# A change to a kernel

A Trainium2 kernel in raw Bass. Each change is traced through the code before it is run; then its result is given, and at the end why.

## The inputs

The reference program's inputs, by name, type and shape:

~~~text
x: float32 [3327, 256]
adj: float32 [3327, 3327]
L0_gnn_W1: float32 [64, 256]
L0_gnn_W2: float32 [64, 64]
L0_gnn_W3: float32 [64, 256]
L0_gnn_U1: float32 [2, 256, 256]
L0_gnn_U2: float32 [2, 256, 256]
L0_gnn_ln_g: float32 [256]
L0_gnn_ln_b: float32 [256]
L0_ffn_gamma: float32 [256]
L0_ffn_beta: float32 [256]
L0_ffn_Wr: float32 [256, 8]
L0_ffn_br: float32 [8]
L0_ffn_W1: float32 [8, 256, 512]
L0_ffn_b1: float32 [8, 512]
L0_ffn_W2: float32 [8, 512, 256]
L0_ffn_b2: float32 [8, 256]
~~~

## The kernel

This version passes the check below. Parts that the changes do not touch are left out, as marked.

~~~python
import concourse.bass as bass
from concourse import mybir
from contextlib import ExitStack
F32 = mybir.dt.float32
I32 = mybir.dt.int32
ALU = mybir.AluOpType
AX = mybir.AxisListType
ACT = mybir.ActivationFunctionType
P = 128
N = 3327
T = -(-N // P)
NP = T * P
LAST = N - (T - 1) * P
D = 256
DK = D // P
DA = 64
TOP_P = 0.9
EPS = 1e-5
CH = 512
# ... lines 20 to 26 stand in the diff
GROUPS = [(g, min(4, T - g)) for g in range(0, T, 4)]
# ... lines 28 to 43 stand in the diff
        gnn = ctx.enter_context(ExitStack())
        def sb(name, shape, dt=F32):
            return gnn.enter_context(nc.sbuf_tensor(name, shape, dt))
        def sb2(name, shape, dt=F32):
            return ctx.enter_context(nc.sbuf_tensor(name, shape, dt))
        def pb(name, cols=512):
            return ctx.enter_context(nc.psum_tensor(name, [P, cols], F32))
        def sem(name):
            return ctx.enter_context(nc.semaphore(name))
        h_dram = nc.dram_tensor("h_dram", (P, T, D), F32, kind="Internal").ap()
        X0 = sb("X0", [P, T, D + 1])
        Xf1 = sb("Xf1", [P, T, D + 1])
        Xa1 = sb("Xa1", [P, T, D])
        QK = sb("QK", [P, NP])
        QKn = sb("QKn", [P, NP])
        ident = sb("ident", [P, P])
        WqkT = sb("WqkT", [P, DK, P])
        W1 = sb("W1", [DA, D])
        W2T = sb("W2T", [DA, DA])
        U1T = sb("U1T", [P, 2, DK, D])
        U2T = sb("U2T", [P, 2, DK, D])
        qw = sb("qw", [DA, 2, P])
        xw = sb("xw", [P, 2, 2, D])
        xT = sb("xT", [P, 4, P])
        hb = sb("hb", [P, 2, D])
        stat = sb("stat", [P, T, 6])
        mv = sb("mv", [P, T, 2])
        rstd = sb("rstd", [P, T])
        banks = [pb(f"bank{i}") for i in range(8)]
        psL = banks[0:2]
        psT = banks[2:4]
        psR = banks[4:6]
        psA = banks[6]
        psM = banks[7]
        x_in, w_in, st_ok, sq_ok, id0, id1 = (sem(n) for n in ("x_in", "w_in", "st_ok", "sq_ok", "id0", "id1"))
        wq_ps, wq_ok, xn_ok, xt_ps, xt_ok, qk_ps, qk_ok, c1 = (sem(n) for n in (
            "wq_ps", "wq_ok", "xn_ok", "xt_ps", "xt_ok", "qk_ps", "qk_ok", "c1"))
        xall = Xf1[:, :, 0:D]
        with nc.Block() as block:
            @block.sync
            def _(sp):
# ... lines 85 to 87 left out
                sp.dma_start(WqkT[:, :, 0:DA], a["W3T"].rearrange("(k p) n -> p k n", p=P)).then_inc(w_in, 16)
                sp.dma_start(U1T[:, :, :, :], a["U1T"].rearrange("s (k p) n -> p s k n", p=P)).then_inc(w_in, 16)
                sp.dma_start(U2T[:, :, :, :], a["U2T"].rearrange("s (k p) n -> p s k n", p=P)).then_inc(w_in, 16)
                sp.wait_ge(w_in, 80)
            @block.gpsimd
            def _(pool):
                pool.memset(ident[:, :], 0.0).then_inc(id0, 1)
                pool.wait_ge(id0, 1)
                pool.affine_select(out=ident[:, :], in_=ident[:, :], compare_op=ALU.not_equal, fill=1.0,
                                   base=0, pattern=[[-1, P]], channel_multiplier=1).then_inc(id1, 1)
            @block.vector
            def _(dve):
# ... lines 100 to 109 left out
                dve.tensor_scalar(rstd[:, :], mv[:, :, 1], EPS, None, ALU.add).then_inc(st_ok, 1)
                dve.wait_ge(sq_ok, 1)
                dve.reciprocal(rstd[:, :], rstd[:, :]).then_inc(c1, 1)
                dve.wait_ge(wq_ps, 1)
                dve.tensor_copy(WqkT[:, :, DA:P], psM[:, 0:P].rearrange("p (k n) -> p k n", k=DK)).then_inc(wq_ok, 1)
                dve.wait_ge(c1, 3)
                for t in range(T):
                    dve.tensor_scalar(X0[:, t, 0:D], xall[:, t, :], mv[:, t, 0:1], rstd[:, t:t + 1],
                                      ALU.subtract, ALU.mult).then_inc(xn_ok, 1)
# ... lines 119 to 121 left out
            def _(act):
                act.wait_ge(st_ok, 1)
                act.activation(rstd[:, :], rstd[:, :], ACT.Sqrt).then_inc(sq_ok, 1)
                for t in range(T):
                    act.wait_ge(xt_ps, t + 1)
                    if t >= 1:
                        act.wait_ge(qk_ps, t)
                    act.copy(xT[:, 0:DK, :], psT[t % 2][:, 0:D].rearrange("p (k n) -> p k n", k=DK)).then_inc(xt_ok, 1)
                    act.wait_ge(qk_ps, t + 1)
                    act.copy(QK[:, t * P:(t + 1) * P], psL[t % 2][:, 0:P]).then_inc(qk_ok, 1)
            @block.tensor
            def _(pe):
                pe.wait_ge(w_in, 80)
                for k in range(DK):
                    last = pe.matmul(psM[:, k * DA:(k + 1) * DA], W1[:, k * P:(k + 1) * P], W2T[:, :],
                                     start=True, stop=True)
                last.then_inc(wq_ps, 1)
                pe.wait_ge(id1, 1)
                pe.wait_ge(wq_ok, 1)
                for t in range(T):
                    pe.wait_ge(xn_ok, t + 1)
                    if t >= 2:
                        pe.wait_ge(xt_ok, t - 1)
                    for k in range(DK):
                        last = pe.transpose(psT[t % 2][:, k * P:(k + 1) * P], X0[:, t, k * P:(k + 1) * P], ident[:, :])
                    last.then_inc(xt_ps, 1)
                    pe.wait_ge(xt_ok, t + 1)
                    if t >= 2:
                        pe.wait_ge(qk_ok, t - 1)
                    for k in range(DK):
                        last = pe.matmul(psL[t % 2][:, 0:P], WqkT[:, k, :], xT[:, k, :], start=(k == 0), stop=(k == DK - 1))
                    last.then_inc(qk_ps, 1)
        L = sb("L", [P, NP])
        E = sb("E", [P, 2, NP])
        M = sb("M", [P, NP])
        adj = sb("adj", [P, 2, HALF, P])
        AT = sb("AT", [P, 2, 4, P])
        CL = sb("CL", [P, 2, NC8])
        CE = sb("CE", [P, 2, NC8])
        U = sb("U", [P, WIN])
        cum = sb("cum", [P, WIN])
        wv = sb("wv", [P, WIN])
        ones = sb("ones", [P, WIN])
        nm = sb("nm", [P, 2])
        S = sb("S", [P, 2])
        st = sb("st", [P, 4])
        new = sb("new", [P, 4])
# ... lines 169 to 175 stand in the diff
        flT = sb("flT", [P, 32])
        fr = sb("fr", [P, 1])
        fg = sb("fg", [1, 4])
        open_i = sb("open_i", [1, 1], I32)
        sinv = sb("sinv", [P, 2])
        rinv = sb("rinv", [P, 1])
        hx = sb("hx", [P, 2, D])
        def step(s):
            Xf, Xa = (X0, X0) if s == 0 else (Xf1, Xa1)
            qk = QK if s == 0 else QKn
# ... lines 186 to 195 stand in the diff
                @block.sync
                def _(sp):
                    for h in range(2):
                        sp.dma_start(adj[:, h, :, :], a["adjT"][0, :, h * HALF:(h + 1) * HALF, :]).then_inc(adj_in[h], 16)
                    with sp.Fori(1, T) as i:
                        for h in range(2):
                            free = sp.snap(i * 2 - 1 + h)
                            src = a["adjT"][bass.ds(i, 1), :, h * HALF:(h + 1) * HALF, :]
                            sp.wait_ge(adj_used, free)
                            sp.dma_start(adj[:, h, :, :], src.rearrange("a p j n -> p (a j) n")).then_inc(adj_in[h], 16)
                @block.gpsimd
                def _(pool):
                    def put(i, p):
                        dst = h_dram[:, bass.ds(i, 1), :]
                        pool.wait_ge(h_ok, i + 1)
                        pool.dma_start(dst, hb[:, p:p + 1, :]).then_inc(h_out, 16)
                    if s == 0:
                        with pool.Fori(0, T // 2) as m:
                            put(m * 2, 0)
                            put(m * 2 + 1, 1)
                    else:
                        for p in range(2):
                            pool.dma_start(hx[:, p:p + 1, :], h_dram[:, p:p + 1, :]).then_inc(hx_in[p], 16)
                        with pool.Fori(0, T // 2 - 1) as m:
                            for p in range(2):
                                put(m * 2 + p, p)
                                pool.dma_start(hx[:, p:p + 1, :], h_dram[:, bass.ds(m * 2 + 2 + p, 1), :]).then_inc(hx_in[p], 16)
                        put(T - 2, 0)
                        put(T - 1, 1)
# ... lines 225 to 241 stand in the diff
                                jt = h * HALF + j
# ... lines 243 to 320 stand in the diff
                    def link(ins):
                        n[0] += 1
                        ins.then_inc(ch, 1)
                        dve.wait_ge(ch, n[0])
# ... lines 325 to 356 stand in the diff
                        link(dve.transpose(flT[:, :], fl[:, :]))
                        link(dve.tensor_reduce(fr[:, :], flT[:, :], AX.X, ALU.max))
                        for q in range(4):
                            last = dve.tensor_copy(fg[0:1, q:q + 1], fr[32 * q:32 * q + 1, :])
                        link(last)
# ... lines 362 to 427 stand in the diff
                            dve.tensor_tensor(E[:, p, :], E[:, p, :], M[:, :], ALU.subtract).then_inc(a_ok, 1)
                        with dve.Else():
# ... lines 430 to 441 stand in the diff
                        if s == 0:
# ... lines 443 to 467 stand in the diff
        xr = sb2("xr", [P, T, D])
        xn = sb2("xn", [P, T, D])
        xnT = sb2("xnT", [P, DK, NP])
        W1e = sb2("W1e", [P, DK, E8, HID])
        W2e = sb2("W2e", [P, HC, E8, D])
        b1T = sb2("b1T", [P, E8, HC])
        b2s = sb2("b2s", [E8, D])
        vec = sb2("vec", [P, 4, D])
        wr = sb2("wr", [P, DK, E8])
        brs = sb2("brs", [P, E8])
        idn = sb2("idn", [P, P])
        stat2 = sb2("stat2", [P, T, 6])
        mv2 = sb2("mv2", [P, T, 2])
        r1 = sb2("r1", [P, T])
        r2 = sb2("r2", [P, T])
        rl = sb2("rl", [P, T, E8])
        top = sb2("top", [P, T, E8])
        wf = sb2("wf", [P, T, E8])
        den = sb2("den", [P, T])
        wT = sb2("wT", [E8, T, P])
        (f_h, f_x, f_w, f_v, f_c, f_sq, f_sqd, f_xn, f_tp, f_te, f_rp, f_rl, f_ex, f_wf, f_wtp, f_wte, f_bp, f_be, i0, i1) = (
            sem(f"f_{k}") for k in range(20))
        with nc.Block() as block:
            @block.sync
            def _(sp):
                sp.dma_start(xn[:, :, :], h_dram).then_inc(f_h, 16)
                sp.dma_start(xr[:, :, :], a["x"].rearrange("(t p) d -> p t d", p=P)).then_inc(f_x, 16)
                sp.dma_start(vec[:, :, :], a["vec"]).then_inc(f_v, 16)
                sp.dma_start(wr[:, :, :], a["Wr"].rearrange("(k p) e -> p k e", p=P)).then_inc(f_v, 16)
                sp.dma_start(brs[:, :], a["br"]).then_inc(f_v, 16)
                sp.dma_start(b2s[:, :], a["b2"]).then_inc(f_v, 16)
                sp.dma_start(b1T[:, :, :], a["b1T"]).then_inc(f_v, 16)
                sp.dma_start(W1e[:, :, :, :], a["W1e"]).then_inc(f_w, 16)
                sp.dma_start(W2e[:, :, :, :], a["W2e"]).then_inc(f_w, 16)
                sp.wait_ge(f_w, 32)
            @block.gpsimd
            def _(pool):
                pool.memset(idn[:, :], 0.0).then_inc(i0, 1)
                pool.wait_ge(i0, 1)
# ... lines 507 to 509 left out
            def _(dve):
                n = [0]
                q = [0]
                def link(ins):
                    n[0] += 1
                    ins.then_inc(f_c, 1)
                    dve.wait_ge(f_c, n[0])
# ... lines 517 to 525 left out
                def rsqrt(r, var):
                    q[0] += 1
                    dve.tensor_scalar(r[:, :], var, EPS, None, ALU.add).then_inc(f_sq, 1)
                    dve.wait_ge(f_sqd, q[0])
                    link(dve.reciprocal(r[:, :], r[:, :]))
                def centre(dst, src, r):
                    for t in range(T):
                        last = dve.tensor_scalar(dst[:, t, :], src[:, t, :], mv2[:, t, 0:1], r[:, t:t + 1],
                                                 ALU.subtract, ALU.mult)
# ... lines 535 to 540 left out
                link(dve.tensor_tensor(xn[:, :, :], xn[:, :, :], over_tiles(0), ALU.mult))
                link(dve.tensor_tensor(xn[:, :, :], xn[:, :, :], over_tiles(1), ALU.add))
                dve.wait_ge(f_x, 16)
                link(dve.tensor_tensor(xr[:, :, :], xr[:, :, :], xn[:, :, :], ALU.add))
                moments(xr)
                rsqrt(r1, mv2[:, :, 1])
                link(dve.tensor_tensor(r2[:, :], r1[:, :], r1[:, :], ALU.mult))
                link(dve.tensor_tensor(r2[:, :], r2[:, :], mv2[:, :, 1], ALU.mult))
                rsqrt(r2, r2[:, :])
                link(dve.tensor_tensor(r1[:, :], r1[:, :], r2[:, :], ALU.mult))
                centre(xn, xr, r1)
                link(dve.tensor_tensor(xn[:, :, :], xn[:, :, :], over_tiles(2), ALU.mult))
                dve.tensor_tensor(xn[:, :, :], xn[:, :, :], over_tiles(3), ALU.add).then_inc(f_xn, 1)
                dve.wait_ge(f_rp, 1)
                link(dve.tensor_tensor(rl[:, :, :], banks[4][:, 0:T * E8].rearrange("p (t e) -> p t e", e=E8),
                                       brs[:, :].rearrange("p (a e) -> p a e", a=1).to_broadcast([P, T, E8]), ALU.add))
# ... lines 557 to 559 left out
                link(dve.tensor_tensor(wf[:, :, :], rl[:, :, :], top[:, :, 0:1].to_broadcast([P, T, E8]), ALU.subtract))
                dve.tensor_tensor(rl[:, :, :], rl[:, :, :], top[:, :, 1:2].to_broadcast([P, T, E8]), ALU.is_ge).then_inc(f_rl, 1)
                dve.wait_ge(f_rl, 1)
                dve.wait_ge(f_ex, 1)
                link(dve.tensor_tensor(wf[:, :, :], wf[:, :, :], rl[:, :, :], ALU.mult))
                link(dve.tensor_reduce(den[:, :], wf[:, :, :], AX.X, ALU.add))
                link(dve.reciprocal(den[:, :], den[:, :]))
                dve.tensor_tensor(wf[:, :, :], wf[:, :, :], den[:, :].rearrange("p (t a) -> p t a", a=1).to_broadcast([P, T, E8]),
                                  ALU.mult).then_inc(f_wf, 1)
                for t in range(T):
                    dve.wait_ge(f_bp, t + 1)
                    dve.tensor_tensor(xr[:, t, :], banks[6 + t % 2][:, 0:D], xr[:, t, :], ALU.add).then_inc(f_be, 1)
                dve.wait_ge(f_be, T)
            @block.scalar
            def _(act):
                for k, r in enumerate((r1, r1, r2)):
                    act.wait_ge(f_sq, k + 1)
                    act.activation(r[:, :], r[:, :], ACT.Sqrt).then_inc(f_sqd, 1)
                for g in range(T // 2):
                    act.wait_ge(f_tp, g + 1)
                    act.copy(xnT[:, :, g * 2 * P:(g + 1) * 2 * P],
                             banks[g % 4][:, :].rearrange("p (k n) -> p k n", k=DK)).then_inc(f_te, 1)
                act.wait_ge(f_rl, 1)
                act.activation(wf[:, :, :], wf[:, :, :], ACT.Exp).then_inc(f_ex, 1)
                for t in range(T):
                    act.wait_ge(f_wtp, t + 1)
                    act.copy(wT[:, t, :], banks[5][0:E8, (t % 4) * P:(t % 4 + 1) * P]).then_inc(f_wte, 1)
            @block.tensor
            def _(pe):
                pe.wait_ge(i1, 1)
                pe.wait_ge(f_xn, 1)
                for g in range(T // 2):
                    if g >= 4:
                        pe.wait_ge(f_te, g - 3)
                    for k in range(DK):
# ... lines 595 to 598 left out
                for t in range(T):
                    pe.wait_ge(f_te, t // 2 + 1)
                    for k in range(DK):
                        last = pe.matmul(banks[4][:, t * E8:(t + 1) * E8], xnT[:, k, t * P:(t + 1) * P], wr[:, k, :],
                                         start=(k == 0), stop=(k == DK - 1))
# ... lines 604 to 619 left out
        with nc.Block() as block:
            @block.tensor
            def _(pe):
                def up(m, e):
                    k8 = m * E8 + e
                    if not (isinstance(m, int) and e < 2):
                        pe.wait_ge(g_ok, k8 - 1)
                    for c in range(HC):
                        for k in range(DK):
                            last = pe.matmul(banks[2 * (e % 2) + c // 2][:, (c % 2) * 2 * P:(c % 2 + 1) * 2 * P],
                                             W1e[:, k, e, c * P:(c + 1) * P], xnT[:, k, bass.ds(m * 2 * P, 2 * P)],
                                             start=(k == 0), stop=(k == DK - 1))
                    last.then_inc(h_psd, 1)
                def down(m, e):
                    k8 = m * E8 + e
                    pe.wait_ge(g_ok, k8 + 1)
                    if not (isinstance(m, int) and e < 2):
# ... lines 637 to 649 left out
                with pe.Fori(1, NB) as m:
                    pair(m)
            @block.scalar
            def _(act):
                def pair(m):
                    for e in range(E8):
                        k8 = m * E8 + e
                        act.wait_ge(h_psd, k8 + 1)
                        if not (isinstance(m, int) and e < 2):
                            act.wait_ge(y_psd, k8 - 1)
                        for c in range(HC):
                            last = act.activation(G[:, e % 2, c, :], banks[2 * (e % 2) + c // 2][:, (c % 2) * 2 * P:(c % 2 + 1) * 2 * P],
                                                  ACT.Gelu, bias=b1T[:, e, c:c + 1])
                        last.then_inc(g_ok, 1)
                pair(0)
                with act.Fori(1, NB) as m:
                    pair(m)
            @block.vector
            def _(dve):
                ws = wfs
                def pair(m):
                    dve.tensor_copy(ws[:, :, :], wf[:, bass.ds(m * 2, 2), :])
                    dve.tensor_copy(acc[:, :, :], xr[:, bass.ds(m * 2, 2), :]).then_inc(xc, 1)
                    dve.wait_ge(xc, m + 1)
                    for e in range(E8):
                        k8 = m * E8 + e
                        dve.wait_ge(y_psd, k8 + 1)
                        for u in range(2):
                            dst = acc[:, u, :]
                            last = dve.scalar_tensor_tensor(dst, banks[4 + e % 2][:, u * D:(u + 1) * D], ws[:, u, e:e + 1],
                                                            acc[:, u, :], ALU.mult, ALU.add)
# ... lines 681 to 686 left out
                    if not (isinstance(m, int)):
# ... lines 688 to 691 left out
                with dve.Fori(1, NB) as m:
                    pair(m)
            @block.sync
            def _(sp):
                with sp.Fori(0, NB - 1) as m:
                    r0 = sp.snap(m * 2 * P)
                    sp.wait_ge(ob_ok, m + 1)
                    sp.dma_start(out[bass.ds(r0, 2 * P), :].rearrange("(u p) d -> p u d", u=2), ob[:, 0, :, :]).then_inc(o_done0, 16)
                sp.wait_ge(ob_ok, NB)
                sp.dma_start(out[(NB - 1) * 2 * P:(NB - 1) * 2 * P + P, :], ob[:, 0, 0, :]).then_inc(o_done0, 16)
                sp.dma_start(out[(NB - 1) * 2 * P + P:N, :], ob[0:LAST, 0, 1, :]).then_inc(o_done0, 16)
                sp.wait_ge(o_done0, 16 * (NB + 1))
_OUT = ((N, D), "float32")
def kernel(**inputs):
# ... lines 706 to 710 left out
    x = np.zeros((NP, D), np.float32)
    x[:N] = g["x"]
    adjp = np.zeros((NP, NP), np.float32)
    adjp[:N, :N] = g["adj"]
    lay = {
# ... lines 716 to 720 left out
        "U1T": g["L0_gnn_U1"].transpose(0, 2, 1),
        "U2T": g["L0_gnn_U2"].transpose(0, 2, 1),
# ... lines 723 to 725 left out
        "W1e": g["L0_ffn_W1"].reshape(E8, DK, P, HID).transpose(2, 1, 0, 3),
# ... lines 727 to 740 left out
~~~

## The check

Each version is built for the chip and then run in the instruction-level simulator with its race detector on. The run must end, and the outputs must be finite and agree with the reference within bounds. A version can fail by a data race, a semaphore race, a deadlock, NaN or inf, wrong values, a read of memory that it has not written, or a refusal by the build. The simulator fills memory that was never written with NaN and refuses most reads of bytes that still belong to an earlier tile. The race detector takes semaphore waits and drains, with what follows from them, as order. Queue order serves between TensorE's matmuls and transposes, except in the row-tile case below; on another engine it does not order a compute instruction's write after an earlier compute instruction's read, whatever the distance. It also counts as data races, when nothing orders them, two engines on one PSUM bank and 32-partition quadrant, reads included; two matmuls from different row tiles of one tiling mode into one bank and quadrant; and two Pool instructions in which different Q7 cores both read or both write the same 16 partitions, the cores being counted from each operand's start partition. A wait on an engine's compute instruction covers its earlier compute instructions. Most reads of SBUF or PSUM bytes last written under another tensor's name are refused, padding included.

## Change 1, to the kernel above

~~~diff
--- before.py
+++ after.py
@@ -20,7 +20,9 @@
 CHUNKS = [(c, min(CH, NP - c)) for c in range(0, NP, CH)]
 G8 = 8
 NC8 = T * G8
-WIN = 32
+WIN0 = 32
+WIN = 64
+AIM = 0.4 * WIN
 LN16 = 2.772588722239781
 MAGIC = 12582912.0
 HALF = T // 2
@@ -28,16 +30,19 @@
 E8 = 8
 HID = 512
 HC = HID // P
-def loop_pairs(eng, front, back):
-    front(0, 0)
-    front(1, 1)
-    back(0, 0)
-    with eng.Fori(0, T // 2 - 1) as m:
-        front(m * 2 + 2, 0)
-        back(m * 2 + 1, 1)
-        front(m * 2 + 3, 1)
-        back(m * 2 + 2, 0)
-    back(T - 1, 1)
+def run_turns(eng, turn):
+    for k in range(-2, 2):
+        turn(k, k % 2)
+    with eng.Fori(0, T // 2 - 2) as m:
+        turn(m * 2 + 2, 0)
+        turn(m * 2 + 3, 1)
+    for k in range(T - 2, T + 2):
+        turn(k, k % 2)
+def there(i):
+    return not isinstance(i, int) or 0 <= i < T
+def reach(eng, semaphore, value):
+    if not isinstance(value, int) or value > 0:
+        eng.wait_ge(semaphore, value)
 def build(nc, a, out):
     ctx = ExitStack()
     with ctx:
@@ -169,7 +174,7 @@
         und = sb("und", [P, 4], I32)
         hiF = sb("hiF", [P, 2])
         tF = sb("tF", [P, 2])
-        lo = sb("lo", [P, 1])
+        loF = sb("loF", [P, 2])
         sm = sb("sm", [P, 16])
         gei = sb("gei", [P, 2], I32)
         fl = sb("fl", [P, 32])
@@ -186,10 +191,10 @@
             adj_in = [sem(f"adj_in{h}_{s}") for h in range(2)]
             hx_in = [sem(f"hx_in{h}_{s}") for h in range(2)]
             (adj_used, qw_ok, lg_ps, lg_ev, cl_ok, e_ok, a_ok, t_ps,
-             t_ev, at_used, xw_ok, xt_ps, xt_ok, z_ps, h_ok, h_out, qn_ok, ch) = (
+             t_ev, at_used, xw_ok, xt_ps, xt_ok, z_ps, h_ok, h_out, ce_ok, ch) = (
                 sem(f"{name}_{s}") for name in (
                     "adj_used", "qw_ok", "lg_ps", "lg_ev", "cl_ok", "e_ok", "a_ok", "t_ps",
-                    "t_ev", "at_used", "xw_ok", "xt_ps", "xt_ok", "z_ps", "h_ok", "h_out", "qn_ok", "ch"))
+                    "t_ev", "at_used", "xw_ok", "xt_ps", "xt_ok", "z_ps", "h_ok", "h_out", "ce_ok", "ch"))
             NCH = len(CHUNKS)
             NG = len(GROUPS)
             with nc.Block() as block:
@@ -225,17 +230,47 @@
                     pool.wait_ge(h_out, 16 * T)
                 @block.tensor
                 def _(pe):
-                    def front(i, p):
-                        pe.wait_ge(qw_ok, i + 1)
-                        for c, (c0, w) in enumerate(CHUNKS):
-                            if not isinstance(i, int):
-                                pe.wait_ge(lg_ev, i * NCH + c - 1)
-                            elif i * NCH + c - 1 > 0:
-                                pe.wait_ge(lg_ev, i * NCH + c - 1)
-                            pe.matmul(psL[(i_par(p) * NCH + c) % 2][:, 0:w], qw[:, p, :], qk[0:DA, c0:c0 + w],
-                                      start=True, stop=True).then_inc(lg_ps, 1)
-                        if not isinstance(i, int) or i >= 2:
-                            pe.wait_ge(xw_ok, i - 1)
+                    def turned(i, p, g):
+                        g0, n = GROUPS[g]
+                        reach(pe, t_ev, i * NG + g - 1)
+                        for y in range(n):
+                            last = pe.transpose(psT[(p * NG + g) % 2][:, y * P:(y + 1) * P],
+                                                E[:, p, (g0 + y) * P:(g0 + y + 1) * P], ident[:, :])
+                        last.then_inc(t_ps, 1)
+                    def attend(i, p, between):
+                        pe.wait_ge(a_ok, i + 1)
+                        turned(i, p, 0)
+                        for g, (g0, n) in enumerate(GROUPS):
+                            if g + 1 < NG:
+                                turned(i, p, g + 1)
+                            if g == 1:
+                                between()
+                            pe.wait_ge(t_ev, i * NG + g + 1)
+                            if g == 0:
+                                reach(pe, xw_ok, i)
+                            for y in range(n):
+                                jt = g0 + y
+                                last = pe.matmul(psA[:, 0:D], AT[:, (p * NG + g) % 2, y, :], Xa[:, jt, 0:D],
+                                                 start=(jt == 0), stop=(jt == T - 1))
+                            last.then_inc(at_used, 1)
+                    def post_turn(i, p):
+                        pe.wait_ge(xw_ok, i + 1)
+                        reach(pe, h_ok, i)
+                        for y in range(4):
+                            last = pe.transpose(psM[:, y * P:(y + 1) * P], xw[:, p, y // 2, (y % 2) * P:(y % 2 + 1) * P],
+                                                ident[:, :])
+                        last.then_inc(xt_ps, 1)
+                    def post_products(i):
+                        pe.wait_ge(xt_ok, i + 1)
+                        for y in range(4):
+                            w = U1T if y < 2 else U2T
+                            last = pe.matmul(psM[:, 0:D], xT[:, y, :], w[:, s, y % 2, :], start=(y == 0), stop=(y == 3))
+                        if s == 0:
+                            for k in range(DK):
+                                last = pe.matmul(psM[:, D:D + P], WqkT[:, k, :], xT[:, 2 + k, :], start=(k == 0), stop=(k == 1))
+                        last.then_inc(z_ps, 1)
+                    def diffuse(i, p):
+                        reach(pe, xw_ok, i - 1)
                         for h in range(2):
                             pe.wait_ge(adj_in[h], i * 16 + 16)
                             for j in range(HALF):
@@ -243,78 +278,63 @@
                                 last = pe.matmul(psR[p][:, 0:D + 1], adj[:, h, j, :], Xf[:, jt, :],
                                                  start=(jt == 0), stop=(jt == T - 1))
                             last.then_inc(adj_used, 1)
-                    def turn(i, p, g):
-                        g0, n = GROUPS[g]
-                        if not isinstance(i, int) or i * NG + g - 1 > 0:
-                            pe.wait_ge(t_ev, i * NG + g - 1)
-                        for y in range(n):
-                            last = pe.transpose(psT[(i_par(p) * NG + g) % 2][:, y * P:(y + 1) * P],
-                                                E[:, p, (g0 + y) * P:(g0 + y + 1) * P], ident[:, :])
-                        last.then_inc(t_ps, 1)
-                    def back(i, p):
-                        pe.wait_ge(a_ok, i + 1)
-                        turn(i, p, 0)
-                        for g, (g0, n) in enumerate(GROUPS):
-                            if g + 1 < NG:
-                                turn(i, p, g + 1)
-                            if g + 2 == NG:
-                                last_turn = True
-                            pe.wait_ge(t_ev, i * NG + g + 1)
-                            if g == 0 and (not isinstance(i, int) or i >= 1):
-                                pe.wait_ge(h_ok, i)
-                            for y in range(n):
-                                jt = g0 + y
-                                last = pe.matmul(psA[:, 0:D], AT[:, (i_par(p) * NG + g) % 2, y, :], Xa[:, jt, 0:D],
-                                                 start=(jt == 0), stop=(jt == T - 1))
-                            last.then_inc(at_used, 1)
-                        pe.wait_ge(xw_ok, i + 1)
-                        if s == 0 and (not isinstance(i, int) or i >= 1):
-                            pe.wait_ge(qn_ok, i)
-                        for y in range(4):
-                            last = pe.transpose(psM[:, y * P:(y + 1) * P], xw[:, p, y // 2, (y % 2) * P:(y % 2 + 1) * P],
-                                                ident[:, :])
-                        last.then_inc(xt_ps, 1)
-                        pe.wait_ge(xt_ok, i + 1)
-                        for y in range(4):
-                            w = U1T if y < 2 else U2T
-                            last = pe.matmul(psA[:, D:2 * D], xT[:, y, :], w[:, s, y % 2, :], start=(y == 0), stop=(y == 3))
-                        if s == 0:
-                            for k in range(DK):
-                                last = pe.matmul(psM[:, 0:P], WqkT[:, k, :], xT[:, 2 + k, :], start=(k == 0), stop=(k == 1))
-                        last.then_inc(z_ps, 1)
-                    loop_pairs(pe, front, back)
+                    def logits(i, p):
+                        pe.wait_ge(qw_ok, i + 1)
+                        for c, (c0, w) in enumerate(CHUNKS):
+                            reach(pe, lg_ev, i * NCH + c - 1)
+                            pe.matmul(psL[(p * NCH + c) % 2][:, 0:w], qw[:, p, :], qk[0:DA, c0:c0 + w],
+                                      start=True, stop=True).then_inc(lg_ps, 1)
+                    def turn(k, p):
+                        if there(k - 2):
+                            post_turn(k - 2, p)
+                        if there(k - 1):
+                            attend(k - 1, 1 - p, lambda: post_products(k - 2) if there(k - 2) else None)
+                        elif there(k - 2):
+                            post_products(k - 2)
+                        if there(k):
+                            diffuse(k, p)
+                        if there(k + 2):
+                            logits(k + 2, p)
+                    run_turns(pe, turn)
                 @block.scalar
                 def _(act):
-                    def queries(i, p):
+                    def candidates(i, p):
+                        act.wait_ge(cl_ok, i + 1)
+                        act.activation(CE[:, p, :], CL[:, p, :], ACT.Exp, bias=nm[:, p:p + 1]).then_inc(ce_ok, 1)
+                    def exponentials(i, p):
+                        reach(act, t_ps, (i - 1) * NG)
+                        act.activation(E[:, p, 0:N], L[:, 0:N], ACT.Exp, bias=nm[:, p:p + 1],
+                                       accum_out=S[:, p:p + 1]).then_inc(e_ok, 1)
+                    def take_logits(i, p):
                         act.copy(qw[:, p, :], qk[DA:P, bass.ds(i * P, P)]).then_inc(qw_ok, 1)
-                    def front(i, p):
-                        queries(i, p)
+                        if there(i - 1):
+                            act.wait_ge(e_ok, i)
                         for c, (c0, w) in enumerate(CHUNKS):
                             act.wait_ge(lg_ps, i * NCH + c + 1)
-                            act.copy(L[:, c0:c0 + w], psL[(i_par(p) * NCH + c) % 2][:, 0:w]).then_inc(lg_ev, 1)
-                        act.wait_ge(cl_ok, i + 1)
-                        act.activation(CE[:, p, :], CL[:, p, :], ACT.Exp, bias=nm[:, p:p + 1])
-                        if not isinstance(i, int) or i >= 2:
-                            act.wait_ge(t_ps, (i - 1) * NG)
-                        act.activation(E[:, p, 0:N], L[:, 0:N], ACT.Exp, bias=nm[:, p:p + 1],
-                                       accum_out=S[:, p:p + 1]).then_inc(e_ok, 1)
-                    def back(i, p):
-                        for g, (g0, n) in enumerate(GROUPS):
-                            act.wait_ge(t_ps, i * NG + g + 1)
-                            if not isinstance(i, int) or i * NG + g - 1 > 0:
-                                act.wait_ge(at_used, i * NG + g - 1)
-                            gb = (i_par(p) * NG + g) % 2
-                            act.copy(AT[:, gb, 0:n, :], psT[gb][:, 0:n * P].rearrange("p (y n) -> p y n", y=n)).then_inc(t_ev, 1)
+                            act.copy(L[:, c0:c0 + w], psL[(p * NCH + c) % 2][:, 0:w]).then_inc(lg_ev, 1)
+                    def take_turned(i, p, g):
+                        g0, n = GROUPS[g]
+                        gb = (p * NG + g) % 2
+                        act.wait_ge(t_ps, i * NG + g + 1)
+                        reach(act, at_used, i * NG + g - 1)
+                        act.copy(AT[:, gb, 0:n, :], psT[gb][:, 0:n * P].rearrange("p (y n) -> p y n", y=n)).then_inc(t_ev, 1)
+                    def take_rows(i):
                         act.wait_ge(xt_ps, i + 1)
-                        if not isinstance(i, int) or i >= 1:
-                            act.wait_ge(z_ps, i)
+                        reach(act, z_ps, i)
                         act.copy(xT[:, :, :], psM[:, :].rearrange("p (y n) -> p y n", y=4)).then_inc(xt_ok, 1)
-                        if s == 0:
-                            act.wait_ge(z_ps, i + 1)
-                            act.copy(xq[:, p, :], psM[:, 0:P]).then_inc(qn_ok, 1)
-                            act.wait_ge(qn_ok, i + 1)
-                            act.copy(QKn[:, bass.ds(i * P, P)], xq[:, p, :])
-                    loop_pairs(act, front, back)
+                    def turn(k, p):
+                        if there(k + 1):
+                            candidates(k + 1, 1 - p)
+                        if there(k - 2):
+                            take_rows(k - 2)
+                        if there(k - 1):
+                            for g in range(NG):
+                                take_turned(k - 1, 1 - p, g)
+                        if there(k + 1):
+                            exponentials(k + 1, 1 - p)
+                        if there(k + 2):
+                            take_logits(k + 2, p)
+                    run_turns(act, turn)
                 @block.vector
                 def _(dve):
                     n = [0]
@@ -325,32 +345,33 @@
                     def fresh():
                         dve.sem_clear(ch)
                         n[0] = 0
-                    def front(i, p):
+                    c = lambda k: sm[:, k:k + 1]
+                    def largest(i, p):
                         fresh()
                         dve.wait_ge(lg_ev, (i + 1) * NCH)
-                        link(dve.memset(sm[:, 15:16], 0.0))
+                        link(dve.memset(c(15), 0.0))
                         for t in range(T):
                             w = P if t < T - 1 else LAST
                             last = dve.max(CL[:, p, t * G8:(t + 1) * G8], L[:, t * P:t * P + w])
                         link(last)
-                        link(dve.tensor_reduce(sm[:, 15:16], CL[:, p, :], AX.X, ALU.max))
-                        dve.tensor_scalar(nm[:, p:p + 1], sm[:, 15:16], -1.0, LN16, ALU.mult, ALU.add).then_inc(cl_ok, 1)
-                    def window(C, TT, Fh):
-                        link(dve.tensor_reduce(sm[:, 1:2], C[:, G8 - 1:NC8:G8], AX.X, ALU.max))
-                        for r in range(WIN // G8):
+                        link(dve.tensor_reduce(c(15), CL[:, p, :], AX.X, ALU.max))
+                        dve.tensor_scalar(nm[:, p:p + 1], c(15), -1.0, LN16, ALU.mult, ALU.add).then_inc(cl_ok, 1)
+                    def window(C, W, TT, Fh):
+                        link(dve.tensor_reduce(c(1), C[:, G8 - 1:NC8:G8], AX.X, ALU.max))
+                        for r in range(W // G8):
                             link(dve.max(U[:, r * G8:(r + 1) * G8], C))
-                            if r < WIN // G8 - 1:
+                            if r < W // G8 - 1:
                                 link(dve.match_replace(C, U[:, r * G8:(r + 1) * G8], C, 0.0))
-                        link(dve.tensor_tensor_scan(cum[:, :], ones[:, :], U[:, :], Fh, ALU.mult, ALU.add))
-                        link(dve.scalar_tensor_tensor(wv[:, :], cum[:, :], TT, U[:, :], ALU.is_ge, ALU.mult))
-                        dve.tensor_reduce(sm[:, 2:3], wv[:, :], AX.X, ALU.max)
-                        link(dve.tensor_tensor(sm[:, 3:4], U[:, WIN - 1:WIN], sm[:, 1:2], ALU.max))
-                        dve.tensor_tensor(new[:, 3:4], sm[:, 2:3], sm[:, 3:4], ALU.is_le)
-                        link(dve.tensor_tensor(new[:, 0:1], sm[:, 2:3], sm[:, 3:4], ALU.max))
-                        link(dve.scalar_tensor_tensor(wv[:, :], U[:, :], new[:, 0:1], U[:, :], ALU.is_gt, ALU.mult,
-                                                      accum_out=sm[:, 4:5]))
-                        link(dve.scalar_tensor_tensor(wv[:, :], U[:, :], new[:, 0:1], U[:, :], ALU.is_ge, ALU.mult,
-                                                      accum_out=sm[:, 5:6]))
+                        link(dve.tensor_tensor_scan(cum[:, 0:W], ones[:, 0:W], U[:, 0:W], Fh, ALU.mult, ALU.add))
+                        link(dve.scalar_tensor_tensor(wv[:, 0:W], cum[:, 0:W], TT, U[:, 0:W], ALU.is_ge, ALU.mult))
+                        dve.tensor_reduce(c(2), wv[:, 0:W], AX.X, ALU.max)
+                        link(dve.tensor_tensor(c(3), U[:, W - 1:W], c(1), ALU.max))
+                        dve.tensor_tensor(new[:, 3:4], c(2), c(3), ALU.is_le)
+                        link(dve.tensor_tensor(new[:, 0:1], c(2), c(3), ALU.max))
+                        link(dve.scalar_tensor_tensor(wv[:, 0:W], U[:, 0:W], new[:, 0:1], U[:, 0:W], ALU.is_gt, ALU.mult,
+                                                      accum_out=c(4)))
+                        link(dve.scalar_tensor_tensor(wv[:, 0:W], U[:, 0:W], new[:, 0:1], U[:, 0:W], ALU.is_ge, ALU.mult,
+                                                      accum_out=c(5)))
                         link(dve.tensor_scalar(new[:, 1:3], sm[:, 4:6], Fh, None, ALU.add))
                     def any_row(x):
                         link(dve.tensor_scalar(fl[:, 0:1], x, 0.0, None, ALU.is_gt))
@@ -362,66 +383,91 @@
                         link(dve.tensor_reduce(open_i[:, :], fg[:, :], AX.X, ALU.max))
                     def still():
                         return dve.value_load(open_i[0:1, 0:1])
-                    def mass(p, t, F):
-                        link(dve.scalar_tensor_tensor(M[:, :], E[:, p, :], t, E[:, p, :], ALU.is_ge, ALU.mult, accum_out=F))
+                    def bracket(TT):
+                        dve.tensor_tensor(gei[:, 0:1], tF[:, 1:2], TT, ALU.is_lt)
+                        dve.tensor_tensor(gei[:, 1:2], tF[:, 1:2], TT, ALU.is_lt)
+                        dve.tensor_tensor(geo[:, 0:1], tF[:, 1:2], TT, ALU.is_ge)
+                        link(dve.tensor_tensor(geo[:, 1:2], tF[:, 1:2], TT, ALU.is_ge))
+                        dve.copy_predicated(hiF[:, :], gei[:, :], tF[:, :])
+                        link(dve.copy_predicated(loF[:, :], geo[:, :], tF[:, :]))
                     def select(i, p):
-                        TT = sm[:, 0:1]
+                        TT = c(0)
                         fresh()
                         dve.wait_ge(e_ok, i + 1)
-                        dve.tensor_scalar(lo[:, :], S[:, p:p + 1], (1 - TOP_P) * 0.9 / NP, None, ALU.mult)
+                        dve.tensor_scalar(loF[:, 0:1], S[:, p:p + 1], (1 - TOP_P) * 0.9 / NP, None, ALU.mult)
+                        dve.tensor_scalar(loF[:, 1:2], S[:, p:p + 1], 0.95, None, ALU.mult)
                         link(dve.tensor_scalar(TT, S[:, p:p + 1], TOP_P, None, ALU.mult))
-                        window(CE[:, p, :], TT, zero[:, 0:1])
+                        window(CE[:, p, :], WIN0, TT, zer[:, 0:1])
+                        dve.tensor_copy(hiF[:, 0:1], new[:, 0:1])
+                        dve.tensor_copy(hiF[:, 1:2], new[:, 2:3])
                         link(dve.tensor_copy(st[:, :], new[:, :]))
                         any_row(st[:, 3:4])
                         with dve.While(still):
                             fresh()
-                            link(dve.tensor_scalar(und[:, :], ones[:, 0:4], st[:, 3:4], None, ALU.mult))
-                            link(dve.tensor_copy(hiF[:, 0:1], st[:, 0:1]))
-                            mass(p, hiF[:, 0:1], hiF[:, 1:2])
-                            dve.tensor_copy(new[:, 2:3], hiF[:, 1:2])
-                            link(dve.tensor_tensor(new[:, 3:4], hiF[:, 1:2], TT, ALU.is_lt))
-                            link(dve.copy_predicated(st[:, 2:4], und[:, 0:2], new[:, 2:4]))
-                            link(dve.tensor_scalar(und[:, :], ones[:, 0:4], st[:, 3:4], None, ALU.mult))
                             for _ in range(2):
-                                link(dve.tensor_scalar(sm[:, 6:7], hiF[:, 0:1].bitcast(I32), 0.5, None, ALU.mult))
-                                link(dve.scalar_tensor_tensor(tF[:, 0:1].bitcast(I32), lo[:, :].bitcast(I32), 0.5,
-                                                              sm[:, 6:7], ALU.mult, ALU.add))
-                                mass(p, tF[:, 0:1], tF[:, 1:2])
-                                dve.tensor_tensor(gei[:, 0:1], tF[:, 1:2], TT, ALU.is_lt)
-                                dve.tensor_tensor(gei[:, 1:2], tF[:, 1:2], TT, ALU.is_lt)
-                                link(dve.tensor_tensor(geo[:, :], tF[:, 1:2], TT, ALU.is_ge))
-                                dve.copy_predicated(hiF[:, :], gei[:, :], tF[:, :])
-                                link(dve.copy_predicated(lo[:, :], geo[:, :], tF[:, 0:1]))
-                            link(dve.scalar_tensor_tensor(M[:, :], E[:, p, :], hiF[:, 0:1], E[:, p, :], ALU.is_lt, ALU.mult))
+                                link(dve.tensor_scalar(c(6), hiF[:, 0:1].bitcast(I32), 0.5, None, ALU.mult))
+                                link(dve.scalar_tensor_tensor(tF[:, 0:1].bitcast(I32), loF[:, 0:1].bitcast(I32), 0.5,
+                                                              c(6), ALU.mult, ALU.add))
+                                link(dve.scalar_tensor_tensor(M[:, :], E[:, p, :], tF[:, 0:1], E[:, p, :],
+                                                              ALU.is_ge, ALU.mult, accum_out=tF[:, 1:2]))
+                                bracket(TT)
+                            link(dve.scalar_tensor_tensor(c(6), hiF[:, 0:1], -AIM, TT, ALU.mult, ALU.add))
+                            dve.tensor_tensor(c(7), loF[:, 1:2], hiF[:, 1:2], ALU.subtract)
+                            link(dve.tensor_tensor(c(6), c(6), hiF[:, 1:2], ALU.subtract))
+                            link(dve.tensor_scalar(c(7), c(7), 1e-9, None, ALU.max))
+                            link(dve.reciprocal(c(7), c(7)))
+                            link(dve.tensor_tensor(c(6), c(6), c(7), ALU.mult))
+                            link(dve.tensor_scalar(c(6), c(6), 0.0, 0.98, ALU.max, ALU.min))
+                            link(dve.tensor_copy(c(8), hiF[:, 0:1].bitcast(I32)))
+                            link(dve.scalar_tensor_tensor(c(7), loF[:, 0:1].bitcast(I32), 1.0, c(8), ALU.mult, ALU.subtract))
+                            dve.tensor_tensor(c(9), c(6), c(7), ALU.mult)
+                            link(dve.tensor_scalar(c(7), c(7), -512.0, None, ALU.is_ge))
+                            link(dve.scalar_tensor_tensor(geo[:, 0:1], c(6), 0.0, c(7), ALU.is_le, ALU.max))
+                            link(dve.tensor_tensor(tF[:, 0:1].bitcast(I32), c(8), c(9), ALU.add))
+                            link(dve.copy_predicated(tF[:, 0:1], geo[:, 0:1], hiF[:, 0:1]))
+                            link(dve.scalar_tensor_tensor(M[:, :], E[:, p, :], tF[:, 0:1], E[:, p, :],
+                                                          ALU.is_lt, ALU.mult, accum_out=c(6)))
                             for t in range(T):
                                 last = dve.max(CE[:, p, t * G8:(t + 1) * G8], M[:, t * P:(t + 1) * P])
-                            link(last)
-                            window(CE[:, p, :], TT, hiF[:, 1:2])
+                            link(dve.tensor_tensor(tF[:, 1:2], S[:, p:p + 1], c(6), ALU.subtract))
+                            window(CE[:, p, :], WIN, TT, tF[:, 1:2])
+                            dve.tensor_tensor(c(6), tF[:, 1:2], TT, ALU.is_ge)
+                            link(dve.tensor_tensor(c(7), tF[:, 0:1], st[:, 0:1], ALU.is_ge))
+                            link(dve.tensor_tensor(c(7), c(6), c(7), ALU.mult))
+                            link(dve.tensor_tensor(c(7), c(7), st[:, 3:4], ALU.mult))
+                            dve.tensor_copy(tS[:, 0:1], tF[:, 1:2])
+                            dve.memset(tS[:, 1:2], 0.0)
+                            link(dve.tensor_scalar(c(8), c(6), -1.0, 1.0, ALU.mult, ALU.add))
+                            dve.tensor_scalar(geo[:, :], ones[:, 0:2], c(7), None, ALU.mult)
+                            link(dve.tensor_scalar(und[:, :], ones[:, 0:4], c(8), st[:, 3:4], ALU.mult, ALU.mult))
+                            link(dve.copy_predicated(st[:, 2:4], geo[:, :], tS[:, :]))
                             link(dve.copy_predicated(st[:, :], und[:, :], new[:, :]))
+                            bracket(TT)
+                            link(dve.copy_predicated(hiF[:, 0:1], und[:, 0:1], new[:, 0:1]))
+                            link(dve.copy_predicated(hiF[:, 1:2], und[:, 0:1], new[:, 2:3]))
                             any_row(st[:, 3:4])
                         fresh()
-                        v, Fg, Fe = st[:, 0:1], st[:, 1:2], st[:, 2:3]
-                        c = lambda k: sm[:, k:k + 1]
+                    def keep(i, p):
+                        TT, v, Fg, Fe = c(0), st[:, 0:1], st[:, 1:2], st[:, 2:3]
+                        dve.tensor_tensor(c(2), Fe, Fg, ALU.subtract)
+                        dve.tensor_tensor(c(3), TT, Fg, ALU.subtract)
                         link(dve.reciprocal(c(1), v))
-                        link(dve.tensor_tensor(c(2), Fe, Fg, ALU.subtract))
-                        link(dve.tensor_tensor(c(3), TT, Fg, ALU.subtract))
-                        link(dve.tensor_tensor(c(2), c(2), c(1), ALU.mult))
-                        link(dve.tensor_tensor(c(3), c(3), c(1), ALU.mult))
-                        link(dve.tensor_scalar(c(2), c(2), MAGIC, -MAGIC, ALU.add, ALU.add))
+                        link(dve.tensor_scalar(sm[:, 2:4], sm[:, 2:4], c(1), None, ALU.mult))
+                        dve.tensor_scalar(c(10), c(2), MAGIC, -MAGIC, ALU.add, ALU.add)
                         link(dve.tensor_scalar(c(4), c(3), MAGIC, -MAGIC, ALU.add, ALU.add))
-                        link(dve.tensor_scalar(c(2), c(2), 1.0, None, ALU.max))
+                        dve.tensor_scalar(c(10), c(10), 1.0, None, ALU.max)
                         link(dve.tensor_tensor(c(5), c(3), c(4), ALU.is_gt))
                         link(dve.tensor_tensor(c(4), c(4), c(5), ALU.add))
-                        link(dve.scalar_tensor_tensor(c(4), c(4), 1.0, c(2), ALU.max, ALU.min))
-                        link(dve.tensor_tensor(c(5), c(2), c(4), ALU.subtract))
-                        link(dve.tensor_tensor(c(5), c(5), v, ALU.mult))
+                        link(dve.scalar_tensor_tensor(c(4), c(4), 1.0, c(10), ALU.max, ALU.min))
+                        dve.tensor_tensor(c(5), c(10), c(4), ALU.subtract)
                         link(dve.scalar_tensor_tensor(c(8), c(4), v, Fg, ALU.mult, ALU.add))
                         link(dve.scalar_tensor_tensor(c(8), S[:, p:p + 1], 1e-12, c(8), ALU.mult, ALU.max))
                         link(dve.reciprocal(sinv[:, p:p + 1], c(8)))
                         any_row(c(5))
                         with dve.If(still()):
                             fresh()
-                            link(dve.reciprocal(c(6), c(2)))
+                            dve.tensor_tensor(c(5), c(5), v, ALU.mult)
+                            link(dve.reciprocal(c(6), c(10)))
                             link(dve.tensor_tensor(c(5), c(5), c(6), ALU.mult))
                             link(dve.tensor_scalar(M[:, :], E[:, p, :], v, c(5), ALU.is_equal, ALU.mult))
                             link(dve.scalar_tensor_tensor(E[:, p, :], E[:, p, :], v, E[:, p, :], ALU.is_ge, ALU.mult))
@@ -430,12 +476,12 @@
                             dve.scalar_tensor_tensor(E[:, p, :], E[:, p, :], v, E[:, p, :],
                                                      ALU.is_ge, ALU.mult).then_inc(a_ok, 1)
                         fresh()
-                    def back(i, p):
-                        select(i, p)
+                    def rows(i, p):
                         dve.wait_ge(adj_used, i * 2 + 2)
                         link(dve.tensor_scalar(rinv[:, :], psR[p][:, D:D + 1], 1.0, None, ALU.add))
                         link(dve.reciprocal(rinv[:, :], rinv[:, :]))
-                        link(dve.tensor_tensor(xw[:, p, 0, :], psR[p][:, 0:D], Xf[:, bass.ds(i, 1), 0:D].rearrange("p a d -> p (a d)"), ALU.add))
+                        link(dve.tensor_tensor(xw[:, p, 0, :], psR[p][:, 0:D],
+                                               Xf[:, bass.ds(i, 1), 0:D].rearrange("p a d -> p (a d)"), ALU.add))
                         link(dve.tensor_scalar(xw[:, p, 0, :], xw[:, p, 0, :], rinv[:, :], None, ALU.mult))
                         dve.wait_ge(at_used, i * NG + NG)
                         dve.tensor_scalar(xw[:, p, 1, :], psA[:, 0:D], sinv[:, p:p + 1], None, ALU.mult).then_inc(xw_ok, 1)
@@ -443,25 +489,35 @@
                             dve.wait_ge(xw_ok, i + 1)
                             dve.tensor_copy(Xf1[:, bass.ds(i, 1), 0:D], xw[:, p, 0:1, :])
                             dve.tensor_copy(Xa1[:, bass.ds(i, 1), :], xw[:, p, 1:2, :])
+                    def sums(i, p):
+                        if s == 0:
                             prev = X0[:, bass.ds(i, 1), 0:D].rearrange("p a d -> p (a d)")
                         else:
                             dve.wait_ge(hx_in[p], (i - p) * 8 + 16)
                             prev = hx[:, p, :]
-                        if not isinstance(i, int) or i >= 1:
-                            dve.wait_ge(h_out, i * 16)
+                        reach(dve, h_out, i * 16)
                         dve.wait_ge(z_ps, i + 1)
-                        dve.tensor_tensor(hb[:, p, :], psA[:, D:2 * D], prev, ALU.add).then_inc(h_ok, 1)
-                    zero = zer
-                    dve.memset(zero[:, :], 0.0)
+                        if s == 0:
+                            dve.tensor_copy(QKn[:, bass.ds(i * P, P)], psM[:, D:D + P])
+                        dve.tensor_tensor(hb[:, p, :], psM[:, 0:D], prev, ALU.add).then_inc(h_ok, 1)
+                    def turn(k, p):
+                        if there(k + 1):
+                            largest(k + 1, 1 - p)
+                        if there(k):
+                            select(k, p)
+                            keep(k, p)
+                        if there(k - 1):
+                            rows(k - 1, 1 - p)
+                        if there(k - 2):
+                            sums(k - 2, p)
+                    dve.memset(zer[:, :], 0.0)
                     dve.memset(ones[:, :], 1.0)
                     dve.memset(fl[:, :], 0.0)
                     link(dve.memset(E[:, :, N:NP], 0.0))
-                    loop_pairs(dve, front, back)
-        def i_par(p):
-            return p
-        xq = sb("xq", [P, 2, P])
+                    run_turns(dve, turn)
         zer = sb("zer", [P, 1])
-        geo = sb("geo", [P, 1], I32)
+        geo = sb("geo", [P, 2], I32)
+        tS = sb("tS", [P, 2])
         step(0)
         step(1)
         gnn.close()
~~~

### Trace

1. Hunks, in order.
 - Constants: WIN0=32, WIN=64, AIM=25.6. U, cum, wv and ones double.
 - `loop_pairs` becomes `run_turns`, with `there` and `reach`.
 - lo [P,1] becomes loF [P,2]. Semaphore qn_ok becomes ce_ok.
 - PE: a turn is post_turn(k-2), attend(k-1) with post_products(k-2) inside it, diffuse(k), logits(k+2). z moves from psA[D:2D] to psM[0:D], the query product to psM[D:D+P].
 - ACT: candidates, take_rows, take_turned, exponentials, take_logits.
 - DVE: largest(k+1), select and keep(k), rows(k-1), sums(k-2). The search is rewritten with an interpolated threshold. Columns c(6) to c(10), geo [P,2] and tS are used.
 - xq is removed.

2. Space and constants. T=26, NCH=7, NG=7. The four windows grow by 4·128=512 bytes per partition. xq gives back 1024 bytes, and loF, geo and tS add 16. The total shrinks.

3. Trip coverage. The prologue runs k=-2..1, with p 0,1,0,1. `Fori(0, 11)` runs k=2..23 and the tail k=24..27. Logits reach k+2=25 at k=23, and sums reach 25 at k=27. At k=27 attend is absent and the `elif` runs post_products(25). Every index 0..25 is met once.

4. Can the turns deadlock? First trips: PE logits(0) takes `qw_ok` 1 from ACT turn -2. DVE turn -1 takes `lg_ev` 7 and gives `cl_ok` 1. ACT turn -1 then does candidates(0), exponentials(0) and logits(1). Middle, k=10: post_turn(8) needs `xw_ok` 9, from rows(8) in DVE turn 9. That needs `at_used` 63, from attend(8) in PE turn 9. attend(9) needs `a_ok` 10, from DVE turn 9. products(8) needs `xt_ok` 9, from take_rows(8), which ACT issues before take_turned(9). logits(12) needs `qw_ok` 13, issued after candidates(11), which needs `cl_ok` 12 from the start of DVE turn 10. Last: sums(25) needs `z_ps` 26 from PE turn 27. Every dependency points to an earlier turn or an earlier place in the same turn, so no cycle forms.

5. Does psM suffer an overlap? post_turn(i) writes all 512 columns after `reach(pe, h_ok, i)`, so after sums(i-1) has read both parts: the QKn copy precedes the h_ok instruction. ACT's read ends at `xt_ok` i+1, before the products overwrite the bank. The second `start=True` clears bits only once the first group is complete. psA is rewritten after `xw_ok` i, and psR[p] after `xw_ok` i-1. psT, AT and psL keep their two-slot counts, since both 7i+g and 7p+g have the parity of i+g.

6. Nobody in the printed lines waits on ce_ok. Is CE then read unordered? select waits `e_ok` i+1, and exponentials(i) is issued on ACT after candidates(i). A wait on an engine's compute instruction covers its earlier compute instructions, so this is ordered. In reverse, candidates(k+1) overwrites CE[1-p] after `cl_ok` k+2, which DVE gives after select(k-1).

7. L, E, S, nm. take_logits(i) waits `e_ok` i, and DVE's reads of L are behind `cl_ok` i. exponentials(k+1) waits `t_ps` 7k, so tile k-1 has left E[1-p]. nm[1-p] is rewritten in largest(k+1), after select(k-1) waited `e_ok` k. S[1-p] follows `cl_ok`.

8. xw[1-p] is rewritten by rows(k-1) after `adj_used` 2k. That comes from diffuse(k-1), which follows post_turn(k-3) on PE. hb waits `h_out` 16i. hx waits 16, then 32, for i=p and i=p+2.

9. The ch semaphore. Each select, each loop body and the If branch open with `fresh()`, and every increment is waited before the clear. At k=26 neither largest nor select runs, so rows(25) continues from count 3, matching straight-line code.

10. DVE hazards in the first half of the loop body. c(6), tF, M and tF[:,1:2] are each linked. `bracket` issues four comparisons, the last linked, so the predicated copies read finished masks. window: c(2) is unlinked, but the linked c(3) covers it, and wv is rewritten only after later links.

11. The interpolation, line by line. c(7)=loF1-hiF1 is unlinked but covered by the next link. c(6) and c(7) are then linked at each use. Then:
 `dve.tensor_tensor(c(9), c(6), c(7), ALU.mult)`
 `link(dve.tensor_scalar(c(7), c(7), -512.0, None, ALU.is_ge))`
 The first reads c(7), bytes 28..31 of sm's row, with no increment and no wait behind it. The second writes the same bytes. Does anything order them? `link` attaches the increment to the second instruction and waits after it, so nothing stands between the two. The race detector does not take queue order on VectorE as ordering a write after an earlier read. The Trainium skill's page "VectorE: DVE Perf Modes" describes a drain after each op but warns that it does not make a same-engine read-after-write safe; here the detector's rule on the write after the read decides. The preceding link, on c(7)=lo-c(8), orders only what came earlier. The accesses overlap unordered.

12. Is that pair reached? It stands in `with dve.While(still)`, entered when any of 128 rows in any of 26 tiles is not settled by the 32-entry window. With 3327 candidates and 0.9 of the mass wanted, an open row is very likely, though the input values are not printed.

13. Remaining places. After the window, the c(6), c(7), c(8), tS, geo and und writes are covered: geo is unlinked, but the following und is linked. keep puts the rounded count in c(10) instead of c(2), so its pairs do not overwrite a just-read column: c(10) from c(2) sits beside c(4) from c(3), then c(10) in place beside c(5) from c(3), c(4). c(5)=c(10)-c(4) sits beside a write of c(8). No second overlap appears there. The largest(0) to largest(1) reuse of c(15) is ordered by `lg_ev` 14, behind `cl_ok` 1.

14. Weighing. The turn schedule, PSUM banks and semaphore counts close. The unlinked read of c(7) followed at once by its overwrite is open on every schedule once the search loop runs, and it precedes any numerical effect. The forecast is a reported data race on sm column 7. Passing would need the loop never to be entered.

Verdict before the run: it fails with a data race (chance of passing: 7 in 100).

### Result

The version passed the check.

## Why change 1 passed

A near version failed with a data race:

~~~text
RaceCondition: Single-core race (core 0)
READ(sm) without proper synchronization with prior op WRITE(sm) which is DVE instruction #1083, but this READ is only synchronized with DVE instructions through #1082.
Prior Instruction I-3120 : DVE TensorScalarPtr wait:S[ch_0]>=50 out=[dt.float32@sm_set+8:[[16, 128], [1, 1]]] in=[dt.float32@sm_set+6:[[16, 128], [1, 1]], -1, 1] op0=AluOpType.mult reverse0=False op1=AluOpType.add reverse1=False apply_transpose=False is_tensor_scalar_addr=False is_scalar_tensor_tensor=False is_tensor_tensor_scan=False negate_second_output=False 
[cut]
~~~

From that version to this one:

~~~diff
--- before.py
+++ after.py
@@ -436,7 +436,7 @@
                             link(dve.tensor_tensor(c(7), c(6), c(7), ALU.mult))
                             link(dve.tensor_tensor(c(7), c(7), st[:, 3:4], ALU.mult))
-                            dve.tensor_scalar(c(8), c(6), -1.0, 1.0, ALU.mult, ALU.add)
                             dve.tensor_copy(tS[:, 0:1], tF[:, 1:2])
                             dve.memset(tS[:, 1:2], 0.0)
+                            link(dve.tensor_scalar(c(8), c(6), -1.0, 1.0, ALU.mult, ALU.add))
                             dve.tensor_scalar(geo[:, :], ones[:, 0:2], c(7), None, ALU.mult)
                             link(dve.tensor_scalar(und[:, :], ones[:, 0:4], c(8), st[:, 3:4], ALU.mult, ALU.mult))
~~~

The riskiest new lines are in the search loop's merge, where mask `und` is built from `c(8)`. The near version issued the write of `c(8)` unlinked after the last linked product into `c(7)`. `tS`, its memset and `geo` followed, none with an increment and wait, before `und` read `c(8)`.

Its message says this: the prior write is `sm` at +8 from +6 with -1 and 1. The later read, likely `und`, was synchronized only through the instruction before that write. In this version the line comes last of the three and reads `link(dve.tensor_scalar(c(8), c(6), -1.0, 1.0, ALU.mult, ALU.add))`, so its wait covers `tS` too. The deciding rule is the message's: a read needs a wait that reaches the write. The Trainium skill's VectorE page likewise denies that the drain makes a same-engine read-after-write safe.

The wait value 50 matches a recount from `fresh()`: 10 links in two bisections, 14 to `tF[:, 1:2]`, 23 in the 64-wide window, then 3 into `c(7)`. The loop body therefore ran, and the `c(9)`/`c(7)` pair at link 19 had already gone unreported. That pair only overwrites after a read. Why the checker accepted it, against its stated rule, no run shows.

On a chip. No chip run of this version is shown, and a pass in the simulator leaves that open.

The trace in hindsight. Step 11 went wrong. It took `dve.tensor_tensor(c(9), c(6), c(7), ALU.mult)` followed by the linked in-place `c(7)` as a certain report. The check's wording on a write after an earlier read supports that suspicion, but the run contradicts it, and the printed code does not explain the difference. Step 14 made that one pair decisive at near certainty. The trace cited the skill's warning, which concerns reads after writes, and those are all closed here.

Step 13 passed over the place that matters, saying only that `c(8)` and its neighbours are covered. It never named the linked `c(8)` line before `und`. Step 12 was right that the loop is entered.

Step 9 miscounted: `rows` has four links (`rinv`, its reciprocal, and two into `xw[:, p, 0, :]`), so `rows(25)` continues from 4, not 3. The conclusion of that step still stands.

To carry over. When small VectorE operations are reordered to save waits, trace each scratch column from its write to its first read and find a wait that reaches that write. Weigh an overwrite after a read separately: the skill's measured same-engine hazard is a read after a write, but the check's stated rule does not take queue order for an overwrite after a read either.
